# A change to a kernel

A Trainium2 kernel in raw Bass. Each change is traced through the code before it is run; then its result is given, and at the end why.

## The inputs

From the reference program:

~~~python
kernel_name = 'mk_seq_postln_d2_jaxref_r4_8d3733'
~~~

The reference program's inputs, by name, type and shape:

~~~text
L0_attn_x: float32 [16, 512, 256]
L0_attn_w_qkv: float32 [768, 256]
L0_attn_b_qkv: float32 [768]
L0_attn_w_out: float32 [256, 256]
L0_attn_b_out: float32 [256]
L0_ffn_gate_w: float32 [16, 256]
L0_ffn_w1: float32 [16, 256, 256]
L0_ffn_w2: float32 [16, 256, 256]
L0_ffn_shared_gu: float32 [512, 256]
L0_ffn_shared_down: float32 [256, 256]
L1_attn_Wq: float32 [256, 256]
L1_attn_bq: float32 [256]
L1_attn_Wk: float32 [256, 16]
L1_attn_bk: float32 [16]
L1_attn_Wv: float32 [256, 16]
L1_attn_bv: float32 [16]
L1_attn_Wo: float32 [256, 256]
L1_attn_bo: float32 [256]
L1_ffn_gate_w: float32 [8, 256]
L1_ffn_w_gate: float32 [8, 128, 256]
L1_ffn_w_up: float32 [8, 128, 256]
L1_ffn_w_down: float32 [8, 256, 128]
~~~

## The kernel

This version passes the check below. Parts that the changes do not touch are left out, as marked.

~~~python
from contextlib import ExitStack
import numpy as np
import concourse.bass as bass
from concourse import mybir
F32, F32R, BF16 = mybir.dt.float32, mybir.dt.float32r, mybir.dt.bfloat16
I32 = mybir.dt.int32
ALU, ACT, AX = mybir.AluOpType, mybir.ActivationFunctionType, mybir.AxisListType
P = 128
NB, S, D = 16, 512, 256
H, HD = 16, 16
TB = S // P
KC = D // P
HALF = HD // 2
GROUPS, GH = 4, 4
SPLITS = 3
STACK = SPLITS * HD
MAX_ROW = P - 2
LEAD = 7
# ... lines 19 to 22 left out
def at(eng, sem, value):
    if not isinstance(value, int) or value > 0:
        eng.wait_ge(sem, value)
def at_most(value, most):
    return min(value, most) if isinstance(value, int) else value
def at_alone(eng, sem, value, passed):
    at(eng, sem, value)
    if not isinstance(value, int):
        eng.sem_inc(passed, 1)
class Chain:
    def __init__(self, eng, sem, per_two):
        self.eng, self.sem, self.n, self.per_two = eng, sem, 0, per_two
    def then(self, instruction, alone=None):
        self.n = self.n + 1
        instruction.then_inc(self.sem, 1)
        if alone:
            at_alone(self.eng, self.sem, self.n, alone)
        else:
            self.eng.wait_ge(self.sem, self.n)
def over_batches(eng, body, first, looped, last, chain=None):
    lo, hi = looped
    for b in range(first, lo):
        body(b)
    before = chain.n if chain else 0
    with eng.Fori(0, (hi - lo) // 2) as i:
        if chain:
            chain.n = i * chain.per_two + before
        body(i * 2 + lo, 0)
        body(i * 2 + (lo + 1), 1)
    if chain:
        chain.n = before + (hi - lo) // 2 * chain.per_two
    for b in range(hi, last + 1):
        body(b)
def exists(b):
    return not isinstance(b, int) or 0 <= b < NB
def spread(ap, dims):
    return bass.AP(ap.tensor, ap.offset, [list(ap.ap[0])] + dims)
def product(pe, out, a, b, start=True, stop=True):
    pe.matmul(out, a[0], b[0], start=start, stop=False)
    pe.matmul(out, a[1], b[0], start=False, stop=False)
    return pe.matmul(out, a[0], b[1], start=False, stop=stop)
class WeightLoads:
    SLOTS = 4
    def __init__(self, nc, ctx):
        self.nc, self.n = nc, 0
        self.landed = [ctx.enter_context(nc.semaphore(f"weights_landed_{i}")) for i in range(self.SLOTS)]
        self.hi_done = ctx.enter_context(nc.semaphore("weights_hi"))
        self.lo_done = ctx.enter_context(nc.semaphore("weights_lo"))
    def load(self, specs, stage, constants, const_landed):
        landed, hi_done, lo_done, SLOTS, first = self.landed, self.hi_done, self.lo_done, self.SLOTS, self.n
        self.n = first + len(specs)
        jobs = list(enumerate(specs, first))
        def staged(n, like):
            dims = list(like.shape[1:])
            flat = stage[n % SLOTS][:, 0:int(np.prod(dims))]
            return flat if len(dims) == 1 else flat.rearrange("p (a b) -> p a b", a=dims[0])
        with self.nc.Block() as block:
            @block.sync
            def _(sp):
                for n, (src, hi, lo) in jobs:
                    if n - first >= SLOTS:
                        sp.wait_ge(lo_done, n - SLOTS + 1)
                    sp.dma_start(staged(n, src), src).then_inc(landed[n % SLOTS], DMA)
                for dst, src in constants:
                    sp.dma_start(dst, src).then_inc(const_landed, DMA)
                sp.wait_ge(const_landed, DMA * len(constants))
            @block.scalar
            def _(act):
                for n, (src, hi, lo) in jobs:
                    act.wait_ge(landed[n % SLOTS], DMA * (n // SLOTS + 1))
                    act.activation(hi, staged(n, src), ACT.Copy).then_inc(hi_done, 1)
            @block.vector
            def _(dve):
                for n, (src, hi, lo) in jobs:
                    dve.wait_ge(hi_done, n + 1)
                    dve.tensor_tensor(lo, staged(n, src), hi, ALU.subtract).then_inc(lo_done, 1)
def attention_layer(nc, sems, weights, passed, name, causal, x_in, x_out, w_qkv, b_qkv, w_out, b_out, tables, ident_in):
    NQ = 4 if causal else 3
    NV = 2 if causal else 1
    NE = 3 if causal else 4
    PW = 1280 if causal else TB * S
    KVH = H if causal else 1
    parts = [(0, 0, 0, 0), (1, 0, 128, 1), (1, 384, 384, 3), (2, 0, 256, 2)] if causal else [
        (kb, 0, 0, kb) for kb in range(TB)]
# ... lines 107 to 113 stand in the diff
    V_AT, XT_AT = ((4, 5), (7, 8)) if causal else ((4,), (8, 9))
    QK_AT, OT_AT, Y_AT, MAX_AT = 10, (7, 8), (11, 12), 1
    TURNS = ([("max", 0), ("max", 1), ("exp", 0), ("max", 2), ("max", 3), ("exp", 1), ("exp", 2), "sums", ("exp", 3)]
             if causal else
             [("exp", 0), ("max", 0), ("exp", 1), ("exp", 2), ("max", 1), "sums", ("max", 2), ("exp", 3), ("max", 3)])
    def e_bank(head, part):
        return (head * NE + part) % E_BANKS
    def m_bank(part):
        return part % M_BANKS
    with ExitStack() as ctx:
        def sb(n, shape, dt=F32):
            return ctx.enter_context(nc.sbuf_tensor(f"{name}_{n}", shape, dt))
        def sem(n):
            return nc.alloc_semaphore(name=f"{name}_{n}")
        q_dram = nc.dram_tensor(f"{name}_q_stacked", [NB, 2, HD, H, S], F32, kind="Internal").ap()
        k_dram = nc.dram_tensor(f"{name}_k_stacked", [NB, 2, HD, H, S], F32, kind="Internal").ap() if causal else None
        qs = sb("q_stack", [P, H, S], F32R)
        ks = sb("k_stack", [P, H if causal else 2, S], F32R)
        probs = sb("probs", [P, 2, GH, PW])
        vo = sb("v_ones", [P, 2, TB, KVH, 32])
        xn = sb("x_to_turn", [P, TB, D])
        xr = sb("x_residual", [P, TB, D])
        xt = [sb(f"xT_{p}", [P, KC, S], F32R) for p in ("hi", "lo")]
        qf = sb("q_projected", [P, 2, S])
        kf = sb("k_projected", [P, 2, S]) if causal else sb("k_projected", [HD, S])
        q_parts = sb("q_parts", [P, 2, 2, S], F32R)
        k_parts = sb("k_parts", [P, 2, 2, S], F32R) if causal else sb("k_parts", [HD, 2, S], F32R)
        mx = sb("row_max", [P, H * TB])
        mh = sb("max_parts", [GH * TB, 2, P], F32R)
        osb = sb("o_raw", [P, S])
        on = sb("o_normed", [P, TB, D])
        ot = [sb(f"oT_{p}", [P, KC, S], F32R) for p in ("hi", "lo")]
        den = sb("denominators", [P, 2, GH * TB])
        hb = sb("h", [P, 2, 2, D])
        stats = sb("stats", [P, 4, 6])
        mv = sb("mean_var", [P, 4, 2])
        veps = sb("var_eps", [P, 4])
        rstd = sb("rstd", [P, 4])
        mhalf = sb("minus_half", [P, 2])
        yo = sb("y_out", [P, TB, D])
        bo = sb("b_out", [P, D])
        ident = sb("identity", [P, P])
        QKC = 2 * D if causal else D + HD
        wqk = [sb(f"w_qk_{p}", [P, KC, QKC], F32R) for p in ("hi", "lo")]
        wv = [sb(f"w_v_{p}", [P, KC, VC], F32R) for p in ("hi", "lo")]
        wo = [sb(f"w_o_{p}", [P, KC, D], F32R) for p in ("hi", "lo")]
        bqk = sb("b_qk", [P, NQ])
        bv = sb("b_v", [P, VC])
        if causal:
            prods = sb("rope_products", [P, 4, S])
            rot = sb("rope_sums", [P, 2, S])
            cs = sb("cos_sin", [P, 2, S])
            mask = sb("causal_mask", [P, S], BF16)
            junk = sb("junk", [P, NM * S], BF16)
        def psum(n, banks):
            return ctx.enter_context(nc.psum_tensor(f"{name}_{n}", [P, banks, S], F32))
        m_ps = psum("ps_max", M_BANKS)
        e_ps = psum("ps_exp", E_BANKS)
        o_ps = psum("ps_o", 1)
        x0_ps = psum("ps_x0", 1)
        x1_ps = psum("ps_x1", 1)
        const_landed, const_made, ks_filled = sem("const_landed"), sem("const_made"), sem("ks_filled")
        CONSTS = 3 if causal else 2
        xn_landed, xr_landed, xr_biased = sem("xn_landed"), sem("xr_landed"), sem("xr_biased")
        q_written, k_written, max_landed = sem("q_written"), sem("k_written"), sem("max_landed")
        stack_landed = [sem(f"stack_landed_{g}") for g in range(GROUPS)]
        ks_landed, stored = sem("ks_landed"), sem("stored")
        m_scored, m_reduced, e_scored, e_exped, masked = (
            sem("m_scored"), sem("m_reduced"), sem("e_scored"), sem("e_exped"), sem("masked"))
        pv_done, o_evac, o_turned, o_normed = sem("pv_done"), sem("o_evac"), sem("o_turned"), sem("o_normed")
        mx_turned, mx_split = sem("mx_turned"), sem("mx_split")
        xt_turned, xt_hi, xt_split = sem("xt_turned"), sem("xt_hi"), sem("xt_split")
        qk_made, qk_evac, v_made, v_evac = sem("qk_made"), sem("qk_evac"), sem("v_made"), sem("v_evac")
        roped, summed = sem("roped"), sem("summed")
        q_hi, q_split, k_hi, k_split = sem("q_hi"), sem("q_split"), sem("k_hi"), sem("k_split")
        on_turned, on_hi, on_split = sem("on_turned"), sem("on_hi"), sem("on_split")
        y_made, y_evac, var_made, rstd_made, y_normed = (
            sem("y_made"), sem("y_evac"), sem("var_made"), sem("rstd_made"), sem("y_normed"))
        dve_order = sem("dve_order")
        dve_passed, pool_passed = passed
        stage = [probs.rearrange("p a b c -> p (a b c)")[:, i * 1024:(i + 1) * 1024] for i in range(WeightLoads.SLOTS)]
        weights.load([
            (w_qkv[0], *[w.rearrange("p c n -> p (c n)") for w in wqk]),
            (w_qkv[1], *[w.rearrange("p c n -> p (c n)") for w in wv]),
            (w_out, *[w.rearrange("p c n -> p (c n)") for w in wo]),
        ], stage, [(ident[:], ident_in), (bqk[:], b_qkv[0]), (bv[:], b_qkv[1]), (bo[:], b_out),
                   *([(cs[:], tables[0])] if causal else [])], const_landed)
        def x_start(b):
            x0 = (qk_evac, at_most((b + 2) * NQ, NB * NQ))
            if isinstance(b, int) and b <= 0:
                return x0, (mx_split, b + 1)
            return x0, (o_normed, (b - 1) * GROUPS + 2)
        with nc.Block() as block:
            @block.tensor
            def _(pe):
                def body(b, par=None):
                    par = b % 2 if isinstance(b, int) else par
                    free = dict(zip(("x0", "x1"), x_start(b)))
                    def bank(which, emptied):
                        at(pe, *free[which])
                        free[which] = emptied
                        return (x1_ps if which == "x1" else x0_ps)[:, 0, :]
                    for s in range(H):
                        g, j = divmod(s, GH)
                        bm, hm = (b, s + LEAD) if s + LEAD < H else (b + 1, s + LEAD - H)
                        def row_scores(*blocks):
                            if not exists(bm):
                                return
                            if hm % GH == 0 and blocks[0] == 0:
                                pe.wait_ge(stack_landed[hm // GH], (bm + 1) * (6 if causal else 3) * DMA)
                                if not causal and hm == 0:
                                    pe.wait_ge(ks_landed, (bm + 1) * 3 * DMA)
                            for qb in blocks:
                                part, col = row_parts[qb]
                                n = (bm * H + hm) * NM + part
                                if col == 0:
                                    at(pe, m_reduced, n - M_BANKS + 1)
                                w = (qb + 1) * P if causal else S
                                kr = ks[0:MAX_ROW, hm, 0:w] if causal else ks[0:MAX_ROW, par if bm is b else 1 - par, :]
                                mm = pe.matmul(m_ps[:, m_bank(part), col:col + w], qs[0:MAX_ROW, hm, qb * P:(qb + 1) * P],
                                               kr, start=True, stop=True)
                                if last_of_part[qb]:
                                    mm.then_inc(m_scored, 1)
                        def exp_scores(i):
                            if not exists(b):
                                return
                            if i == 0 and j == 0:
                                pe.wait_ge(max_landed, (b * GROUPS + g + 1) * 2 * DMA)
                            bk, col, q0, kb = parts[i]
                            done = [p[0] for p in parts]
                            n = (b * H + s) * NE + bk
                            if bk not in done[:i]:
                                at(pe, e_exped, n if s == 0 and bk == 0 and not causal else n - E_BANKS + 1)
                            kr = ks[:, s if causal else par, kb * P:(kb + 1) * P]
                            w = (S - q0) if causal else S
                            mm = pe.matmul(e_ps[:, e_bank(s, bk), col:col + w], kr, qs[:, s, q0:S], start=True, stop=True)
                            if bk not in done[i + 1:]:
                                mm.then_inc(e_scored, 1)
                        def sums():
                            bp, gp = (b, g - 1) if g else (b - 1, GROUPS - 1)
                            if not exists(bp):
                                return
                            G = bp * GROUPS + gp
                            pp = par if bp is b else 1 - par
                            if j == 0:
                                if causal:
                                    pe.wait_ge(masked, (bp * H) + gp * GH + GH)
                                else:
                                    pe.wait_ge(e_exped, (bp * H + gp * GH + GH) * NE)
                                pe.wait_ge(v_evac, (bp + 1) * NV)
                                at(pe, o_evac, G)
                            kb = j
                            q0 = kb * P if causal else 0
                            c0 = start_of[kb]
                            for hh in range(GH):
                                head = gp * GH + hh if causal else 0
                                mm = pe.matmul(o_ps[32 * hh:32 * hh + 32, 0, q0:S], vo[:, pp, kb, head, :],
                                               probs[:, gp % 2, hh, c0:c0 + S - q0], start=kb == 0, stop=kb == TB - 1)
                            if j == GH - 1:
                                mm.then_inc(pv_done, 1)
                        for step in TURNS:
                            if step == "sums":
                                sums()
                            elif step[0] == "max":
                                row_scores(step[1])
                            else:
                                exp_scores(step[1])
                        if s in V_AT[:NV] and exists(b + 1):
                            i = V_AT.index(s)
                            pe.wait_ge(xt_split, (b + 2) * KC)
                            ps = bank("x0", (v_evac, (b + 1) * NV + i + 1))
                            for t in range(TB // NV):
                                for c in range(KC):
                                    tok = slice((i * (TB // NV) + t) * P, (i * (TB // NV) + t + 1) * P)
                                    mm = product(pe, ps[:, t * VC:(t + 1) * VC], [x[:, c, tok] for x in xt],
                                                 [w[:, c, :] for w in wv], c == 0, c == KC - 1)
                            mm.then_inc(v_made, 1)
                        if s in XT_AT and exists(b + 2):
                            c = XT_AT.index(s)
                            pe.wait_ge(xn_landed, (b + 3) * DMA)
                            ps = bank("x0", (xt_split, (b + 2) * KC + c + 1))
                            for t in range(TB):
                                mm = pe.transpose(ps[:, t * P:(t + 1) * P], xn[:, t, c * P:(c + 1) * P], ident[:])
                            mm.then_inc(xt_turned, 1)
                        if QK_AT <= s < QK_AT + NQ and exists(b + 2):
                            i = s - QK_AT
                            pe.wait_ge(xt_split, (b + 3) * KC)
                            ps = bank("x0", (qk_evac, (b + 2) * NQ + i + 1))
                            n = P if causal or i < 2 else HD
                            for c in range(KC):
                                mm = product(pe, ps[0:n, :], [w[:, c, i * P:i * P + n] for w in wqk],
                                             [x[:, c, :] for x in xt], c == 0, c == KC - 1)
                            mm.then_inc(qk_made, 1)
                        if s % GH == MAX_AT:
                            bt, gt = (b, g + 1) if g + 1 < GROUPS else (b + 1, 0)
                            if exists(bt):
                                pe.wait_ge(m_reduced, (bt * H + gt * GH + GH) * NM)
                                ps = bank("x1", (mx_split, bt * GROUPS + gt + 1))
                                pe.transpose(ps[0:GH * TB, 0:P], mx[:, gt * GH * TB:(gt + 1) * GH * TB],
                                             ident[:]).then_inc(mx_turned, 1)
                        if s % GH == 2:
                            bt, gt = (b, g - 2) if g >= 2 else (b - 1, g + 2)
                            if exists(bt):
                                G = bt * GROUPS + gt
                                pe.wait_ge(o_evac, G + 1)
                                ps = bank("x1", (o_normed, G + 1))
                                for t in range(TB):
                                    mm = pe.transpose(ps[:, t * P:(t + 1) * P], osb[:, t * P:(t + 1) * P], ident[:])
                                mm.then_inc(o_turned, 1)
                        if s in OT_AT and exists(b - 1):
                            c = OT_AT.index(s)
                            pe.wait_ge(o_normed, b * GROUPS)
                            ps = bank("x1", (on_split, (b - 1) * KC + c + 1))
                            for t in range(TB):
                                mm = pe.transpose(ps[:, t * P:(t + 1) * P], on[:, t, c * P:(c + 1) * P], ident[:])
                            mm.then_inc(on_turned, 1)
# ... lines 330 to 341 left out
            def _(act):
                def body(b, par=None):
                    for s in range(H):
# ... lines 345 to 352 left out
                        if exists(b):
                            if j == 0:
                                at(act, pv_done, b * GROUPS + g - 1)
                            for c in range(NE):
                                act.wait_ge(e_scored, (b * H + s) * NE + c + 1)
                                act.activation(probs[:, g % 2, j, c * S:c * S + width[c]], e_ps[:, e_bank(s, c), 0:width[c]],
                                               ACT.Exp, scale=SCALE).then_inc(e_exped, 1)
# ... lines 360 to 401 left out
            def _(dve):
                chain = Chain(dve, dve_order, 0)
                def body(b, par=None):
# ... lines 405 to 413 left out
                    def other_work(s, qb):
                        g, j = divmod(s, GH)
                        if qb == 1 and s in V_AT[:NV] and exists(b + 1):
# ... lines 417 to 423 left out
                        if qb == (3 if causal else 2) and s in XT_AT and exists(b + 2):
                            c = XT_AT.index(s)
                            dve.wait_ge(xt_hi, (b + 2) * KC + c + 1)
                            dve.tensor_tensor(xt[1][:, c, :], x0_ps[:, 0, :], xt[0][:, c, :],
                                              ALU.subtract).then_inc(xt_split, 1)
                        if qb == 1 and s % GH == MAX_AT:
                            bt, gt = (b, g + 1) if g + 1 < GROUPS else (b + 1, 0)
                            if exists(bt):
                                G = bt * GROUPS + gt
                                dve.wait_ge(mx_turned, G + 1)
                                at(dve, max_landed, G * 2 * DMA)
                                mt = x1_ps[0:GH * TB, 0, 0:P]
                                chain.then(dve.tensor_copy(mh[:, 0, :], mt))
                                dve.tensor_tensor(mh[:, 1, :], mt, mh[:, 0, :], ALU.subtract).then_inc(mx_split, 1)
                        if qb == 2 and s % GH == 2:
                            bt, gt = (b, g - 2) if g >= 2 else (b - 1, g + 2)
                            if exists(bt):
                                dve.wait_ge(o_turned, bt * GROUPS + gt + 1)
                                o4 = x1_ps[:, 0, :].rearrange("p (t h e) -> p t h e", t=TB, h=GH)
                                sums = o4[:, :, :, HD:HD + 1].rearrange("p t h e -> p t (h e)")
                                d4 = [den[:, i, :].rearrange("p (t h) -> p t h", t=TB) for i in range(2)]
                                if causal:
                                    chain.then(dve.tensor_scalar(d4[0], sums, SUM_EPS, None, ALU.add))
                                    sums = d4[0]
                                chain.then(dve.reciprocal(d4[1], sums))
                                r = spread(den[:, 1, :], [[GH, TB], [1, GH], [0, HD]])
                                o = on[:, :, gt * GH * HD:(gt + 1) * GH * HD].rearrange("p t (h d) -> p t h d", d=HD)
                                dve.tensor_tensor(o, o4[:, :, :, 0:HD], r, ALU.mult).then_inc(o_normed, 1)
                        def lo_part(parts, whole, hi_there, split):
                            dve.wait_ge(hi_there, b + 2)
                            if len(parts.shape) == 4:
                                e = qb - 2
                                ins = dve.tensor_tensor(parts[:, 1, e], whole[:, e], parts[:, 0, e], ALU.subtract)
                            else:
                                ins = dve.tensor_tensor(parts[:, 1], whole[:], parts[:, 0], ALU.subtract)
                            if qb == 3:
                                ins.then_inc(split, 1)
                        if qb >= 2 and s == 0 and exists(b + 1):
                            lo_part(q_parts, rot if causal else qf, q_hi, q_split)
                        if qb >= (2 if causal else 3) and s == 3 and exists(b + 1):
                            lo_part(k_parts, rot if causal else kf, k_hi, k_split)
                        if qb == 1 and s in OT_AT and exists(b - 1):
                            c = OT_AT.index(s)
                            dve.wait_ge(on_hi, (b - 1) * KC + c + 1)
                            dve.tensor_tensor(ot[1][:, c, :], x1_ps[:, 0, :], ot[0][:, c, :],
                                              ALU.subtract).then_inc(on_split, 1)
                        if qb in (2, 3) and s in Y_AT and exists(b - 1):
                            i = Y_AT.index(s)
                            if qb == 2:
                                dve.wait_ge(y_made, (b - 1) * 2 + i + 1)
                                at(dve, y_normed, (b - 2) * 2 + i + 1)
                                dve.wait_ge(xr_biased, b)
                                src = x1_ps[:, 0, :].rearrange("p (t d) -> p t d", t=2)
                                dve.tensor_tensor(hb[:, i], src, xr[:, 2 * i:2 * i + 2, :], ALU.add).then_inc(y_evac, 1)
                            else:
                                dve.wait_ge(y_evac, (b - 1) * 2 + i + 1)
                                dve.bn_stats(stats[:, 2 * i, :], hb[:, i, 0, :])
                                chain.then(dve.bn_stats(stats[:, 2 * i + 1, :], hb[:, i, 1, :]), dve_passed)
                                dve.bn_aggr(mv[:, 2 * i, :], stats[:, 2 * i, :])
                                chain.then(dve.bn_aggr(mv[:, 2 * i + 1, :], stats[:, 2 * i + 1, :]))
                                dve.tensor_scalar(veps[:, 2 * i:2 * i + 2],
                                                  mv[:, 2 * i:2 * i + 2, 1:2].rearrange("p t e -> p (t e)"),
                                                  LN_EPS, None, ALU.add).then_inc(var_made, 1)
                        if causal and qb == 3 and s in (13, 14) and exists(b - 1):
                            normalise(s - 13)
                    if isinstance(b, int) and b == -2:
                        dve.memset(ks[:].bitcast(F32), -1.0).then_inc(ks_filled, 1)
                    if isinstance(b, int) and b == -1:
                        dve.wait_ge(const_made, CONSTS)
                    for s in range(H):
                        bm, hm = (b, s + LEAD) if s + LEAD < H else (b + 1, s + LEAD - H)
                        for qb in range(TB):
                            if s:
                                other_work(s - 1, qb)
                            if exists(bm):
                                part, first = row_parts[qb]
                                n = (bm * H + hm) * NM + part
                                if causal:
                                    if first == 0:
                                        at(dve, m_reduced, n - NM + 1)
                                        at_alone(dve, m_scored, n + 1, dve_passed)
                                else:
                                    dve.wait_ge(m_scored, n + 1)
                                w = (qb + 1) * P if causal else S
                                col = mx[:, hm * TB + qb:hm * TB + qb + 1]
                                scores = m_ps[:, m_bank(part), first:first + w]
                                if causal:
                                    ins = dve.tensor_tensor_reduce(junk[:, S * part + first:S * part + first + w], scores,
                                                                   mask[:, S - w:S], 1.0, MASKED, ALU.add, ALU.max, col)
                                else:
                                    ins = dve.tensor_reduce(col, scores, AX.X, ALU.max)
                                if last_of_part[qb]:
                                    ins.then_inc(m_reduced, 1)
                chain.per_two = 2 * (GROUPS * (3 if causal else 2) + 2 * 2)
                over_batches(dve, body, -2, (2, 14), NB, chain)
            @block.gpsimd
            def _(pool):
                pool.memset(mhalf[:], -0.5)
                pool.memset(vo[:], 0.0).then_inc(const_made, 1)
                pool.wait_ge(const_made, 1)
                pool.memset(vo[:, :, :, :, HD:HD + 1], 1.0)
                if causal:
                    pool.memset(mask[:], 0.0).then_inc(const_made, 1)
                    pool.wait_ge(const_made, 2)
                    pool.affine_select(out=mask[:], in_=mask[:], pattern=[[-1, S]], compare_op=ALU.is_ge,
                                       fill=MASKED, base=384, channel_multiplier=1)
                pool.memset(qs[:].bitcast(F32), 0.0).then_inc(const_made, 1)
                def body(b, par=None):
                    for s in range(H):
                        g, j = divmod(s, GH)
                        if causal and exists(b):
                            at_alone(pool, e_exped, (b * H + s + 1) * NE, pool_passed)
                            for kbs, step in (((0, 1, 2), 512), ((3,), 0)):
                                starts = sorted(start_of[kb] for kb in range(TB))
                                first = 896 if len(kbs) == 1 else 0
                                dims = [[512, 3], [1, P]] if first == 0 else [[1, P]]
                                blk = spread(probs[:, g % 2, j, first:first + 1], dims)
                                pattern = [[0, 3], [1, P]] if first == 0 else [[1, P]]
                                ins = pool.affine_select(out=blk, in_=blk, pattern=pattern, compare_op=ALU.is_ge,
                                                         fill=0.0, base=0, channel_multiplier=-1)
                            ins.then_inc(masked, 1)
                        if causal:
                            for slot, which, ahead, part in ((12, 0, 2, 0), (13, 0, 2, 1), (15, 1, 2, 0), (0, 1, 1, 1)):
                                bt = b + ahead
                                if s == slot and exists(bt):
                                    src = (qf, kf)[which]
                                    if part == 0:
                                        pool.wait_ge(qk_evac, bt * NQ + 2 * which + 2)
                                        at(pool, summed, bt * 2 + which)
                                    for e in range(2):
                                        pool.tensor_tensor(prods[:, 2 * part + e, :], src[:, e, :],
                                                           cs[:, (e + part) % 2, :], ALU.mult).then_inc(roped, 1)
                            for slot, which, ahead in ((14, 0, 2), (1, 1, 1)):
                                bt = b + ahead
                                if s == slot and exists(bt):
                                    pool.wait_ge(roped, (bt * 2 + which + 1) * 4)
                                    at(pool, *((q_split, bt + 1) if which else (k_split, bt)))
                                    pool.tensor_tensor(rot[:, 0, :], prods[:, 0, :], prods[:, 1, :], ALU.subtract)
                                    pool.tensor_tensor(rot[:, 1, :], prods[:, 2, :], prods[:, 3, :],
                                                       ALU.add).then_inc(summed, 1)
                        if s == 8 and exists(b - 1):
                            pool.wait_ge(xr_landed, b * DMA)
                            pool.tensor_tensor(xr[:], xr[:], spread(bo[:], [[0, TB], [1, D]]), ALU.add).then_inc(xr_biased, 1)
                        if s in Y_AT and exists(b - 1):
                            i = Y_AT.index(s)
                            n = (b - 1) * 2 + i
                            pool.wait_ge(var_made, n + 1)
                            at(pool, y_normed, n - 1)
                            half = slice(2 * i, 2 * i + 2)
                            pool.tensor_tensor(rstd[:, half], veps[:, half], mhalf[:], ALU.pow).then_inc(rstd_made, 1)
                            if not causal:
                                at(pool, stored, (b - 1) * DMA)
                                pool.tensor_tensor(yo[:, half], hb[:, i], spread(mv[:, 2 * i:2 * i + 1, :], [[2, 2], [0, D]]),
                                                   ALU.subtract).then_inc(rstd_made, 1)
                                pool.wait_ge(rstd_made, 2 * (n + 1))
                                pool.tensor_tensor(yo[:, half], yo[:, half], spread(rstd[:, half], [[1, 2], [0, D]]),
                                                   ALU.mult).then_inc(y_normed, 1)
                over_batches(pool, body, -2, (2, 14), NB)
            @block.sync
            def _(sp):
                def rows(x, b):
                    return x[bass.ds(b, 1)].rearrange("o (t p) d -> p (o t) d", p=P)
                def body(b, par=None):
                    par = b % 2 if isinstance(b, int) else par
                    if isinstance(b, int) and b == -1:
                        sp.wait_ge(const_made, CONSTS)
                        sp.wait_ge(ks_filled, 1)
                    for s in range(H):
                        g = s // GH
                        if s % GH == MAX_AT:
                            bt, gt = (b, g + 1) if g + 1 < GROUPS else (b + 1, 0)
                            if exists(bt):
                                sp.wait_ge(mx_split, bt * GROUPS + gt + 1)
                                for r in range(2):
                                    sp.dma_start(qs[MAX_ROW + r:MAX_ROW + r + 1, gt * GH:(gt + 1) * GH, :].bitcast(F32),
# ... lines 599 to 616 left out
                        if s % GH == MAX_AT:
                            bt, gt = (b + 1, g - 1) if g else (b, GROUPS - 1)
                            if exists(bt):
# ... lines 620 to 625 left out
                                for n, (rq, rk) in enumerate(((0, 0), (0, 1), (1, 0))):
                                    for dram, stack, r in ((q_dram, qs, rq), (k_dram, ks, rk))[:2 if causal else 1]:
# ... lines 628 to 638 left out
def sorted_glu_layer(nc, sems, x_in, x_out, gate, up_w, down_w, ident_in):
# ... lines 640 to 646 left out
    PAD, SLOTS = 8, 8
# ... lines 648 to 653 left out
    with ExitStack() as ctx:
# ... lines 655 to 679 left out
        before = sb("before", [P, P], BF16)
        ones = sb("ones", [P, P], BF16)
        first = sb("first_row", [P, E])
# ... lines 683 to 746 left out
        with nc.Block() as block:
            @block.tensor
            def _(pe):
# ... lines 750 to 805 left out
                def up(i):
                    pe.wait_ge(g_split, i + 1)
                    at(pe, gated, i - 1)
                    for s in range(2):
                        for c in range(KC):
                            mm = product(pe, h_ps[:, i % 2, s * 2 * P:(s + 1) * 2 * P],
                                         [x[:, i % 2, c, s, :] for x in xt],
                                         [flat[:, bass.ds(owners[2 * i + s] + (part + c * 2 * P), 2 * P)]
                                          for part in (HI, LO)],
# ... lines 815 to 822 left out
                def down(i):
                    pe.wait_ge(h_split, i + 1)
                    at(pe, z_made, i - 1)
                    for s in range(2):
                        mm = product(pe, y_ps[:, i % 2, s * D:(s + 1) * D], [x[:, i % 2, s, :] for x in ht],
                                     [flat[:, bass.ds(owners[2 * i + s] + (part + KC * 2 * P), D)] for part in (HI, LO)])
# ... lines 829 to 908 left out
            def _(dve):
# ... lines 910 to 978 left out
                chain.then(dve.tensor_tensor(count[:], base[:], first[:], ALU.subtract))
# ... lines 980 to 1042 left out
            def _(pool):
# ... lines 1044 to 1061 left out
                pool.tensor_copy(first[:], first_i[:])
# ... lines 1063 to 1131 left out
def mixture_layer(nc, sems, x_rows_in, x_out, gate, up_w, down_w, ident_in):
# ... lines 1133 to 1140 left out
    PAD, SLOTS, YS = 8, 8, 4
    ROW, ID = D + E + 4, D + E
    SUMS = 3
# ... lines 1144 to 1154 left out
    with ExitStack() as whole:
# ... lines 1156 to 1158 left out
        with ExitStack() as experts:
# ... lines 1160 to 1164 left out
            first = per_expert("first_row", [P, E])
# ... lines 1166 to 1169 left out
            with ExitStack() as ctx:
# ... lines 1171 to 1198 left out
                before = sb("before", [P, P], BF16)
# ... lines 1200 to 1226 left out
                with nc.Block() as block:
# ... lines 1228 to 1432 left out
                    def _(pool):
# ... lines 1434 to 1447 left out
                        pool.tensor_copy(first[:], first_i[:]).then_inc(const_made, 1)
# ... lines 1449 to 1494 left out
            with ExitStack() as ctx:
# ... lines 1496 to 1514 left out
                with nc.Block() as block:
# ... lines 1516 to 1528 left out
                    def _(dve):
                        chain = Chain(dve, order, 0)
                        dve.tensor_scalar(pad_at[:], base[:], -1.0, None, ALU.add).then_inc(tables_made, 1)
                        chain.then(dve.tensor_tensor(count[:], base[:], first[:], ALU.subtract))
# ... lines 1533 to 1565 left out
            with ExitStack() as ctx:
# ... lines 1567 to 1590 left out
                with nc.Block() as block:
                    @block.tensor
                    def _(pe):
# ... lines 1594 to 1612 left out
                        def up(i):
                            pe.wait_ge(g_split, i + 1)
                            at(pe, silu_made, i - 1)
                            for s in range(2):
                                for c in range(KC):
                                    mm = product(pe, h_ps[:, i % 2, s * 2 * P:(s + 1) * 2 * P],
                                                 [x[:, i % 2, c, s, :] for x in xt],
                                                 [flat[:, bass.ds(owners[2 * i + s] + (part + c * 2 * P), 2 * P)]
                                                  for part in (HI, LO)],
# ... lines 1622 to 1631 left out
                        def down(i):
                            pe.wait_ge(h_split, i + 1)
                            at(pe, y_scaled, i - 1)
                            for s in range(2):
                                for c in range(2):
                                    mm = product(pe, y_ps[:, i % 2, s * D:(s + 1) * D], [x[:, i % 2, c, s, :] for x in hst],
                                                 [flat[:, bass.ds(owners[2 * i + s] + (part + UP + c * D), D)]
                                                  for part in (HI, LO)],
# ... lines 1640 to 1754 left out
        with ExitStack() as ctx:
            def sb(n, shape, dt=F32):
                return ctx.enter_context(nc.sbuf_tensor(f"{name}_{n}", shape, dt))
            part = sb("parts", [P, 3, SUMS, TB, D])
# ... lines 1759 to 1770 left out
            with nc.Block() as block:
# ... lines 1772 to 1781 left out
                def _(dve):
                    chain = Chain(dve, order, 0)
                    for b in range(NB):
# ... lines 1785 to 1787 left out
                        a = [part[:, b % 3, i].rearrange("p t d -> p (t d)") for i in range(SUMS)]
# ... lines 1789 to 1812 left out
                def _(sp):
                    def load(b):
                        at(sp, combined, b - 2)
                        for i, a in enumerate((x_in, shared_out, empty)):
                            sp.dma_start(part[:, b % 3, i], by_tile(a, b)).then_inc(parts_landed[b % 3], DMA)
# ... lines 1818 to 1897 left out
~~~

## The check

Each version is built for the chip and then run in the instruction-level simulator with its race detector on. The run must end, and the outputs must be finite and agree with the reference within bounds. A version can fail by a data race, a semaphore race, a deadlock, NaN or inf, wrong values, a read of memory that it has not written, or a refusal by the build. The simulator fills memory that was never written with NaN and refuses most reads of bytes that still belong to an earlier tile.

## Change 1, to the kernel above

~~~diff
--- before.py
+++ after.py
@@ -107,7 +107,7 @@
     start_of = {kb: bank * S + col for bank, col, q0, kb in parts}
     width = {0: S, 1: S, 2: 256} if causal else {kb: S for kb in range(TB)}
     VC = D if causal else HD
-    E_BANKS, M_BANKS = (2, 3) if causal else (3, 2)
+    E_BANKS, M_BANKS = 2, 3
     row_parts = [(0, 0), (0, P), (1, 0), (2, 0)] if causal else [(qb, 0) for qb in range(TB)]
     NM = row_parts[-1][0] + 1
     last_of_part = [qb == TB - 1 or row_parts[qb + 1][0] != row_parts[qb][0] for qb in range(TB)]
~~~

### Trace

1. The diff has one hunk, in `attention_layer`. `E_BANKS, M_BANKS` becomes 2, 3 for both variants. For causal these are the old values. For the non-causal layer `e_ps` goes from 3 banks to 2 and `m_ps` from 2 banks to 3. The constants feed `e_bank`, `m_bank`, `at(pe, e_exped, ...)`, `at(pe, m_reduced, ...)` and the two `psum(...)` shapes.

2. Does PSUM still fit? 3 (`m_ps`) + 2 (`e_ps`) + 1 + 1 + 1 = 8 banks of 2 KiB, the same total as before. Every matmul output has at most 512 fp32 columns, which is one bank. Space is fine.

3. `e_ps`, non-causal: `NE` = 4 and `e_bank(head, part)` = (head*4+part) % 2. The running index n = (b*H+s)*4+bk has the same parity as head*4+part, because b*64 is even. Head 0 uses banks 0,1,0,1 and head 1 again 0,1,0,1. The previous user of n's bank is n-2. The wait is `n - E_BANKS + 1` = n-1 on `e_exped`, which means indices 0..n-2 are done. For n=5 the wait is 4, so 0..3 are done and 3 is the previous user. The special case at s=0, bk=0 waits for n, which is stronger. The scalar engine reads `e_ps[:, e_bank(s, c), ...]` after `e_scored` reaches n+1. These reads are covered.

4. Can the tighter e wait deadlock? The matmul for index n needs the exp of n-2, which needs `e_scored` n-1, issued earlier on the tensor queue. No cycle appears in the printed exp lines. The scalar engine's interleaved evacuation work is left out, so its part is not checked here.

5. `m_ps`, non-causal: `row_parts` = [(0,0),(1,0),(2,0),(3,0)], so `NM` = 4 and `last_of_part` is true for all four. `m_bank(part)` = part % 3 takes the part alone, not n. Each head uses banks 0,1,2,0, and then the next head starts at bank 0 again. Before the change, 4 % 2 = 0 kept the part and n in step. Now 4 % 3 is 1.

6. Waits within a head: `at(pe, m_reduced, n - M_BANKS + 1)` is n-2, so indices 0..n-3 are reduced. Part 3 of head 0 (n=3) waits for 1; bank 0 was last used by n=0, which is covered. Part 1 of head 1 (n=5) uses bank 1, last used by n=1; the wait for 3 covers it. Part 2 (n=6) uses bank 2, last used by n=2; the wait for 4 covers it.

7. Part 0 of head 1 (n=4) uses bank 0, last used by n=3. The wait is `m_reduced` >= 2, so only n=0 and n=1 are reduced. The reader `dve.tensor_reduce(col, scores, AX.X, ALU.max)` for n=3 reads bank 0 after `m_scored` >= 4 and may be pending or running. Does another wait close this?

8. First trips: b=-1, s=9 gives bm=0, hm=0; s=10 gives hm=1. Between `("max", 3)` at s=9 and `("max", 0)` at s=10 the queue does the XT_AT transposes for c=1. Their wait through `bank("x0", ...)` is on `xt_split` from c=0. The vector engine issues that subtraction in `other_work(8, 2)`, before its qb=2 reduction of s=9, so it does not imply the reduction of n=3. MAX_AT at s=9 has bt=-1 and is skipped. The `exp` steps are skipped because b=-1 does not exist. `sums` has no existing batch. Nothing orders the reduction of n=3 before the matmul of n=4.

9. Middle trip: b=3, s=1 handles head 8. The transpose at s=1 waits for `m_reduced` (3*16+4+4)*4, which is heads up to 7 only. Then s=2 starts head 9 part 0 with n = (48+9)*4 = 228 and waits for 226, while bank 0 still belongs to index 227. `exp_scores(0)` waits only on `e_exped`, whose chain runs through the scalar engine. The last head of a batch meets the next batch's head 0 in the same way. The hazard recurs at every head boundary with no printed wait to close it.

10. The two accesses are a TensorE write and a VectorE read of one bank on all quadrants. The Trainium skill's PSUM page says such a pair must be guarded by semaphore per bank, and that a collision gives an error and wrong data. In causal mode `NM` = 3 equals `M_BANKS`, so that layer is untouched.

11. Weighing: exp banks and space hold. The row-max bank 0 is rewritten while its last scores are unordered with the write, from the second head of the first batch on. The detector is expected to report that conflict before any value comparison. No hang is seen in the printed lines, since the m wait became looser. The forecast is a data race on `m_ps` bank 0.

Verdict before the run: it fails with a data race (chance of passing: 3 in 100).

### Result

The version failed with a data race.

~~~text
PsumBankConflict: PSUM bank conflict (core 0): PE WRITE(l1_ps_max) and the earlier DVE READ(l1_ps_max) both use PSUM bank 0, partitions 0-31, and nothing orders them: the earlier instruction is DVE instruction #4106 and engine PE is only synchronized with DVE instructions through #4104.
Prior Instruction I-46811 : DVE TensorReduce wait:S[l1_m_scored]>=4 out=[dt.float32@l1_row_max_set+3:[[64, 128], [1, 1]]] in=[dt.float32@l1_ps_max_set:[[1536, 128], [1, 512]]] op=AluOpType.max axis=AxisListType.X  update:S[l1_m_reduced]++1
Current Instruction I-41915 :  PE Matmult wait:S[l1_m_reduced]>=2 out=[dt.float32@l1_ps_max_set:[[1536, 128], [1, 512]]] in=[dt.float32r@l1_k_stack_set:[[1024, 126], [1, 512]], dt.float32r@l1_q_stack_set+512:[[8192, 126], [1, 128]]] start_tensor_calc=True stop_tensor_calc=True tile_size=(128, 128) tile_position=(0, 0)  update:S[l1_m_scored]++1
~~~

## Why change 1 failed

Another version passed the same check. Against the failing version:

~~~diff
--- before.py
+++ after.py
@@ -118,8 +118,8 @@
              [("exp", 0), ("max", 0), ("exp", 1), ("exp", 2), ("max", 1), "sums", ("max", 2), ("exp", 3), ("max", 3)])
     def e_bank(head, part):
         return (head * NE + part) % E_BANKS
-    def m_bank(part):
-        return part % M_BANKS
+    def m_bank(head, part):
+        return (head * NM + part) % M_BANKS
     with ExitStack() as ctx:
         def sb(n, shape, dt=F32):
             return ctx.enter_context(nc.sbuf_tensor(f"{name}_{n}", shape, dt))
@@ -227,10 +227,10 @@
                                 part, col = row_parts[qb]
                                 n = (bm * H + hm) * NM + part
                                 if col == 0:
-                                    at(pe, m_reduced, n - M_BANKS + 1)
+                                    at(pe, m_reduced, n if hm == 0 and part == 0 and not causal else n - M_BANKS + 1)
                                 w = (qb + 1) * P if causal else S
                                 kr = ks[0:MAX_ROW, hm, 0:w] if causal else ks[0:MAX_ROW, par if bm is b else 1 - par, :]
-                                mm = pe.matmul(m_ps[:, m_bank(part), col:col + w], qs[0:MAX_ROW, hm, qb * P:(qb + 1) * P],
+                                mm = pe.matmul(m_ps[:, m_bank(hm, part), col:col + w], qs[0:MAX_ROW, hm, qb * P:(qb + 1) * P],
                                                kr, start=True, stop=True)
                                 if last_of_part[qb]:
                                     mm.then_inc(m_scored, 1)
@@ -243,7 +243,7 @@
                             done = [p[0] for p in parts]
                             n = (b * H + s) * NE + bk
                             if bk not in done[:i]:
-                                at(pe, e_exped, n if s == 0 and bk == 0 and not causal else n - E_BANKS + 1)
+                                at(pe, e_exped, n - E_BANKS + 1)
                             kr = ks[:, s if causal else par, kb * P:(kb + 1) * P]
                             w = (S - q0) if causal else S
                             mm = pe.matmul(e_ps[:, e_bank(s, bk), col:col + w], kr, qs[:, s, q0:S], start=True, stop=True)
@@ -506,7 +506,7 @@
                                     dve.wait_ge(m_scored, n + 1)
                                 w = (qb + 1) * P if causal else S
                                 col = mx[:, hm * TB + qb:hm * TB + qb + 1]
-                                scores = m_ps[:, m_bank(part), first:first + w]
+                                scores = m_ps[:, m_bank(hm, part), first:first + w]
                                 if causal:
                                     ins = dve.tensor_tensor_reduce(junk[:, S * part + first:S * part + first + w], scores,
                                                                    mask[:, S - w:S], 1.0, MASKED, ALU.add, ALU.max, col)
~~~

In the non-causal layer `NM` is 4, but `m_bank(part)` returned `part % M_BANKS` with `M_BANKS` now 3. Each head therefore used banks 0, 1, 2, 0, and the next head began at bank 0 again.

The PE wait `n - M_BANKS + 1` protects only a bank last used by index n-3 or earlier. For batch 0, head 1, part 0, n is 4 and the wait is `m_reduced` >= 2, so only indices 0 and 1 are known to be reduced. Bank 0 still holds index 3.

The message names this pair. The DVE TensorReduce has `l1_m_scored` >= 4 and output `l1_row_max_set+3`. The Matmult has `l1_m_reduced` >= 2 and query offset 512, which is head 1.

The repair cures it. `(head * NM + part) % M_BANKS` puts index n in the bank of n-3 within a batch, in both the matmul and the DVE read. Each batch has 64 indices and 64 % 3 is 1, so a batch's index 0 lands on the bank its predecessor just used; there the wait becomes `n`.

The deciding rule is the Trainium skill's PSUM page: a TensorE write and a VectorE read of one bank and quadrant must be ordered by semaphore. It reports an error and wrong data on trn2 when they overlap, so a chip would be harmed whenever these two do (not run).

The trace in hindsight. Step 7 decided it: n=4 reuses bank 0 of n=3 behind a wait for 2, exactly the reported pair. Step 8 correctly placed it at b=-1, s=9 to s=10, and found that the one wait it names between them, on `xt_split`, does not cover the reduction of n=3. Recounting step 9 gives 224 for the transpose wait, 226 for the matmul wait and index 227 in bank 0, as implied or written there.

Step 4 left the scalar engine's omitted work open; the failing run does not settle it, but the passing version keeps two exp banks with the wait `n - E_BANKS + 1`, so that arrangement ran to the end. Step 9's later recurrences are not run. In the old kernel `M_BANKS` 2 divided `NM` 4, which protected these lines.

To carry over. When a change alters the number of banks in a rotation, check that the bank index and the wait count use the same running index or, where the bank index restarts (at a head or at a batch), that the count divides the indices between restarts or the restart has its own wait.
